# A change to a kernel

A Trainium2 kernel in Tile for eight cores. Each change is traced through the code before it is run; then its result is given, and at the end why.

## The inputs

From the reference program:

~~~python
kernel_name = 'mk_macaron_d1_jaxref_r4_af0282'
~~~

The reference program's inputs, by name, type and shape, before any split over the cores:

~~~text
L0_attn_X: bfloat16 [4, 512, 512]
L0_attn_ln_w: bfloat16 [512]
L0_attn_ln_b: bfloat16 [512]
L0_attn_W_in: bfloat16 [512, 1536]
L0_attn_W_out: bfloat16 [512, 512]
L0_ffn_gate_w: bfloat16 [512, 64]
L0_ffn_bias: bfloat16 [64]
L0_ffn_w_gate: bfloat16 [64, 512, 192]
L0_ffn_w_up: bfloat16 [64, 512, 192]
L0_ffn_w_down: bfloat16 [64, 192, 512]
L0_ffn_ws_gate: bfloat16 [512, 192]
L0_ffn_ws_up: bfloat16 [512, 192]
L0_ffn_ws_down: bfloat16 [192, 512]
~~~

## The kernel

This version passes the check below.

~~~python
import numpy as np
import concourse.bass as bass
from concourse import mybir
from concourse.kernels.custom_comms.operand import DstId, remote_transfer
from concourse.libnrt import (
    TRN2_NUM_CORES_PER_NODE,
    PhysicalAddress,
    get_dma_mask_from_physical,
    logical_to_physical_core_id,
)
A = mybir.AluOpType
AF = mybir.ActivationFunctionType
AX = mybir.AxisListType
BF = mybir.dt.bfloat16
F32 = mybir.dt.float32
F16 = mybir.dt.float16
I32 = mybir.dt.int32
U32 = mybir.dt.uint32
ALL = [list(range(8))]
M8 = ("core_a", "core_b", "hbm")
def input_shard_spec():
    return {
        "L0_attn_X": (("core_a", "core_b"), "hbm", None),
        "L0_ffn_w_gate": (M8, None, None),
        "L0_ffn_w_up": (M8, None, None),
        "L0_ffn_w_down": (M8, None, None),
    }
def _consts():
    p = np.arange(128)
    ident = np.eye(128)
    upper = (p[:, None] < p[None, :]).astype(np.float64)
    ones = np.ones((128, 128))
    i = np.arange(16)
    tok = (1 + 2 * p[:, None, None] + (256 * (i // 2) + i % 2)[None, :, None] + np.zeros((1, 1, 8))).reshape(128, 128)
    S = np.zeros((128, 8, 8, 12))
    for hi in range(12):
        for e in range(8):
            for lo in range(8):
                S[hi * 8 + e, lo, lo, hi] = 1
    S = S.reshape(128, 768)
    diag = np.zeros((128, 8))
    for hi in range(12):
        for e in range(8):
            diag[hi * 8 + e, e] = 1
    return np.concatenate([ident, upper, ones, tok, S, diag], 1).astype(np.float16)
def _rope():
    inv = 1.0 / 10000.0 ** (np.arange(0, 16, 2) / 16.0)
    ang = np.arange(512)[:, None] * inv[None, :]
    cos = np.repeat(np.cos(ang), 2, axis=1)
    sin = np.stack([-np.sin(ang), np.sin(ang)], axis=-1).reshape(512, 16)
    tab = np.concatenate([cos, sin], 1)
    return np.concatenate([tab, tab / np.sqrt(32.0)], 0).astype(np.float32)
def _partners():
    plans = []
    for slot in range(2):
        phys = [logical_to_physical_core_id(lg, slot, trn_type="TRN2") for lg in range(TRN2_NUM_CORES_PER_NODE)]
        plans.append({phys[lg]: phys[lg ^ 1] for lg in range(TRN2_NUM_CORES_PER_NODE)})
    assert plans[0] == plans[1]
    for a, b in plans[0].items():
        assert a // 8 == b // 8 and get_dma_mask_from_physical(a, b) == 0xFFFF
    return plans[0]
def _pair_swap(tc, dst, src, stream):
    partner = _partners()
    with tc.collective(replica_groups=ALL, shared_outs=[dst], sems=2, stream=stream) as cc:
        passed = cc.remote_sem_update_broadcast(cc.sems[1]).ins
        for arm in tc.SwitchCoreId([mybir.EngineType.Pool], n=TRN2_NUM_CORES_PER_NODE):
            pa = PhysicalAddress.from_phys(partner[arm.pa.phys])
            cc.remote_dma_fused([remote_transfer(dst_ids=[DstId(rid=pa.rid, pnc=pa.pnc)], dma_engine_mask=0xFFFF,
                                                 remote_sem=cc.sems[0].sem, src=src, dst=dst)])
        cc.wait_inc(cc.sems[0], 16, acquire=[dst])
        cc.wait_inc(cc.sems[1], passed.remote_sem_inc(), acquire=[dst])
def kernel(tc, ins, outs):
    nc = tc.nc
    X = ins["L0_attn_X"].rearrange("b s d -> (b s) d")
    out = outs[0].rearrange("b s d -> (b s) d")
    pid = nc.partition_id()
    cst_d = nc.inline_tensor(_consts(), name="cst_tab")
    identb_d = nc.inline_tensor(np.eye(128).astype(mybir.dt.np(BF)), name="identb_tab")
    rope_d = nc.inline_tensor(_rope(), name="rope_tab")
    with (
        tc.manual_schedule(engines={mybir.EngineType.SP, mybir.EngineType.Pool, mybir.EngineType.DVE}),
        tc.sbuf_pool(name="w", bufs=1) as wp,
        tc.sbuf_pool(name="act", bufs=1) as ap,
        tc.sbuf_pool(name="work", bufs=2) as wk,
        tc.tile_pool(name="dram", bufs=1, space=bass.MemoryType.DRAM) as dp,
    ):
        x0b = ap.tile([128, 2, 512], BF, name="x0b")
        xv = X.rearrange("(p t) d -> p t d", t=2)
        identb = wp.tile([128, 128], BF, name="identb")
        nc.sync.dma_start(out=x0b[:, 0], in_=xv[:, 0])
        nc.scalar.dma_start(out=x0b[:, 1], in_=xv[:, 1])
        nc.sync.dma_start(out=identb[:], in_=identb_d[:, :])
        cst = wp.tile([128, 4 * 128 + 768 + 8], F16, name="cst")
        nc.scalar.dma_start(out=cst[:], in_=cst_d[:, :])
        ident = cst[:, 0:128]
        upper = cst[:, 128:256]
        ones = cst[:, 256:384]
        tokc = cst[:, 384:512]
        Ssel = cst[0:96, 512:1280].rearrange("p (l s) -> p l s", l=8)
        diag = cst[0:96, 1280:1288]
        gw = wp.tile([128, 4, 64], BF, name="gw")
        nc.sync.dma_start(out=gw[:], in_=ins["L0_ffn_gate_w"].rearrange("(p c) e -> p c e", c=4))
        biasb = wp.tile([128, 64], BF, name="biasb")
        nc.sync.dma_start(out=biasb[:], in_=ins["L0_ffn_bias"][:].unsqueeze(0).broadcast_to([128, 64]))
        wsg = wp.tile([128, 4, 192], BF, name="wsg")
        wsu = wp.tile([128, 4, 192], BF, name="wsu")
        wsd = wp.tile([96, 2, 512], BF, name="wsd")
        nc.sync.dma_start(out=wsg[:], in_=ins["L0_ffn_ws_gate"].rearrange("(p c) f -> p c f", c=4))
        nc.sync.dma_start(out=wsu[:], in_=ins["L0_ffn_ws_up"].rearrange("(p c) f -> p c f", c=4))
        nc.sync.dma_start(out=wsd[:], in_=ins["L0_ffn_ws_down"].rearrange("(p c) d -> p c d", c=2))
        lnwb = wp.tile([128, 2, 4], BF, name="lnwb")
        nc.sync.dma_start(out=lnwb[:, 0], in_=ins["L0_attn_ln_w"].rearrange("(p c) -> p c", c=4))
        nc.sync.dma_start(out=lnwb[:, 1], in_=ins["L0_attn_ln_b"].rearrange("(p c) -> p c", c=4))
        wg = [wp.tile([128, 4, 192], BF, name=f"wg{e}") for e in range(8)]
        wu = [wp.tile([128, 4, 192], BF, name=f"wu{e}") for e in range(8)]
        wd = [wp.tile([96, 2, 512], BF, name=f"wd{e}") for e in range(8)]
        wgv = ins["L0_ffn_w_gate"].rearrange("e (p c) f -> e p c f", c=4)
        wuv = ins["L0_ffn_w_up"].rearrange("e (p c) f -> e p c f", c=4)
        wdv = ins["L0_ffn_w_down"].rearrange("e (p c) d -> e p c d", c=2)
        zt = wp.tile([128, 512], F16, name="zt")
        nc.gpsimd.memset(zt[:], 0.0)
        ybuf = {f: dp.tile([2240, 512], F16, name=f"y{f}") for f in "12"}
        paced = []
        def load(out, in_, pace=5, after=None):
            d = nc.sync.dma_start(out=out, in_=in_)
            if after is not None:
                tc.add_manual_dep(d.ins, after.ins.name, mybir.DependencyInfo(mybir.DependencyClass.Sync, mybir.DependencyReason.DATA), reason="hold back")
            if pace:
                if len(paced) >= pace:
                    tc.add_manual_dep(d.ins, paced[-pace], mybir.DependencyInfo(mybir.DependencyClass.Sync, mybir.DependencyReason.DATA), reason="pace")
                paced.append(d.ins.name)
        def load_expert(e, after=None):
            pace = 5 if e else 0
            load(wg[e][:], wgv[e], pace, after)
            load(wu[e][:], wuv[e], pace)
            load(wd[e][:], wdv[e], pace)
        def zero(f, h):
            y = ybuf[f]
            load(y[256 * h:256 * h + 256].rearrange("(p q) d -> p q d", q=2), zt[:].unsqueeze(1).broadcast_to([128, 2, 512]), 4)
            if h == 7:
                load(y[2048:2240].rearrange("(p q) d -> p q d", q=2), zt[0:96].unsqueeze(1).broadcast_to([96, 2, 512]), 4)
        load_expert(0)
        win = wp.tile([128, 4, 1536], BF, name="win")
        wout = wp.tile([128, 4, 512], BF, name="wout")
        ropeK = wp.tile([128, 2, 32], F32, name="ropeK")
        Qm = wp.tile([128, 4, 4, 256], F16, name="Qm")
        ropeQ = wp.tile([128, 2, 32], F32, name="ropeQ")
        def load_win(k, after):
            load(win[:, :, k * 512:(k + 1) * 512], ins["L0_attn_W_in"].rearrange("(p c) f -> p c f", c=4)[:, :, k * 512:(k + 1) * 512], after=after)
        def load_attn(after):
            load(ropeK[:], rope_d[bass.ds((pid % 2) * 256, 256), :].rearrange("(p t) f -> p t f", t=2))
            load(ropeQ[:], rope_d[bass.ds((pid % 2) * 256 + 512, 256), :].rearrange("(p t) f -> p t f", t=2))
            load_win(0, after)
            load_win(2, None)
            wv = ins["L0_attn_W_out"].rearrange("(c p) d -> p c d", p=128)
            for h in range(2):
                load(wout[:, 2 * h:2 * h + 2], wv[:, 2 * h:2 * h + 2])
        iotaHi = wp.tile([128, 1, 12, 8], F16, name="iotaHi")
        iotaLo = wp.tile([128, 8, 128], F16, name="iotaLo")
        dumi = wp.tile([96, 8], F32, name="dumi")
        mhalf = wp.tile([128, 4], F32, name="mhalf")
        nc.vector.memset(mhalf[:], -0.5)
        bias = wp.tile([128, 1, 64], F32, name="bias")
        bmin = wp.tile([128, 1], F32, name="bmin")
        lnw = wp.tile([128, 2, 4], F32, name="lnw")
        dum = wp.tile([1, 4], F32, name="dum")
        nc.vector.memset(dum[:], 0.0)
        def table(func, dep=None):
            nc.scalar.activation(dum[0:1, 1:2], dum[0:1, 0:1] if dep is None else dep, func, scale=0.0)
        table(AF.Silu)
        v3 = lambda a: a.rearrange("p (g e) -> p g e", e=8)
        class Front:
            def __init__(f, tag):
                f.tag = tag
                f.raw = tag == "1"
                if f.raw:
                    f.lgs = wk.tile([128, 2, 64], F32, name="lgs", tag="lgs")
                    f.csum = wk.tile([128, 64], F32, name="csum", tag="csum")
                f.xh = ap.tile([128, 2, 512], F16, name="xh" + tag, tag="xh")
                f.th = wk.tile([128, 2, 64], F32, name="th", tag="th")
                f.st = wk.tile([128, 2, 6], F32, name="st" + tag, tag="st")
                f.mv = ap.tile([128, 2, 2], F32, name="mv" + tag, tag="mv")
                f.ve = ap.tile([128, 2], F32, name="ve" + tag, tag="ve")
                f.rs = ap.tile([128, 2], F32, name="rs" + tag, tag="rs")
                f.xT = ap.tile([128, 4, 256], F16, name="xT" + tag, tag="xT")
                f.sb = wk.tile([128, 2, 64], F32, name="sb", tag="sb")
                f.g8 = wk.tile([128, 16, 8], F32, name="g8", tag="g8")
                f.gs = wk.tile([128, 2, 8], F32, name="gs", tag="gs")
                f.gm8 = wk.tile([128, 2, 8], F32, name="gm8", tag="gm8")
                f.tmp = wk.tile([128, 2, 64], F32, name="tmp", tag="tmp")
                f.t8 = wk.tile([128, 2, 8], F32, name="t8", tag="t8")
                f.mk = wk.tile([128, 8, 2, 8], F16, name="mk", tag="mk")
                f.mki = None
            def raw_logits(f):
                xr = ap.tile([128, 4, 256], BF, name="xr")
                with tc.psum_pool(name="psR", bufs=2) as ps:
                    for t in range(2):
                        pt = ps.tile([128, 4, 128], BF, name="ptr", tag="ptr")
                        for c in range(4):
                            nc.tensor.transpose(pt[:, c], x0b[:, t, c::4], identb[:])
                        nc.scalar.copy(xr[:, :, t * 128:(t + 1) * 128], pt[:])
                    lg = ps.tile([128, 2, 64], F32, name="lg", tag="lg", bufs=1)
                    cs = ps.tile([128, 64], F32, name="cs", tag="cs", bufs=1)
                    for c in range(4):
                        nc.tensor.matmul(cs[:], lhsT=ones, rhs=gw[:, c], start=(c == 0), stop=(c == 3))
                    nc.scalar.activation(f.csum[:], cs[:], AF.Copy, scale=-0.5)
                    for t in range(2):
                        for c in range(4):
                            nc.tensor.matmul(lg[:, t], lhsT=xr[:, c, t * 128:(t + 1) * 128], rhs=gw[:, c], start=(c == 0), stop=(c == 3))
                    nc.scalar.activation(f.lgs[:], lg[:], AF.Copy, scale=0.5)
            def stats(f, x, t):
                nc.vector.bn_stats(f.st[:, t], x)
                nc.vector.bn_aggr(f.mv[:, t], f.st[:, t])
                nc.vector.tensor_scalar(f.ve[:, t:t + 1], f.mv[:, t, 1:2], 1e-5, None, op0=A.add)
                nc.gpsimd.tensor_tensor(f.rs[:, t:t + 1], in0=f.ve[:, t:t + 1], in1=mhalf[:, 0:1], op=A.pow)
            def raw_tanh(f, t):
                nc.vector.scalar_tensor_tensor(f.lgs[:, t], in0=f.csum[:], scalar=f.mv[:, t, 0:1], in1=f.lgs[:, t], op0=A.mult, op1=A.add)
                nc.scalar.activation(f.th[:, t], f.lgs[:, t], AF.Tanh, scale=f.rs[:, t:t + 1])
            def rows(f, x, t):
                nc.vector.tensor_scalar(f.xh[:, t], x, f.mv[:, t, 0:1], f.rs[:, t:t + 1], op0=A.subtract, op1=A.mult)
            def xpose(f, ps, t, tag):
                pt = ps.tile([128, 4, 128], F16, name="pt", tag=tag)
                for c in range(4):
                    nc.tensor.transpose(pt[:, c], f.xh[:, t, c::4], ident)
                nc.scalar.copy(f.xT[:, :, t * 128:(t + 1) * 128], pt[:])
            def logits(f, lg, t):
                for c in range(4):
                    nc.tensor.matmul(lg, lhsT=f.xT[:, c, t * 128:(t + 1) * 128], rhs=gw[:, c], start=(c == 0), stop=(c == 3))
            def gate1(f, t):
                nc.vector.scalar_tensor_tensor(f.sb[:, t], in0=f.th[:, t], scalar=0.5, in1=bias[:, 0], op0=A.mult, op1=A.add)
                for g in range(8):
                    nc.vector.max(f.g8[:, 8 * t + g], f.sb[:, t, 8 * g:8 * g + 8])
            def gate2(f, ts):
                for t in ts:
                    nc.vector.tensor_tensor(f.gs[:, t], in0=f.g8[:, 8 * t:8 * t + 8, 0], in1=f.g8[:, 8 * t:8 * t + 8, 1], op=A.add)
                for t in ts:
                    nc.vector.max(f.gm8[:, t], f.gs[:, t])
                for t in ts:
                    nc.vector.scalar_tensor_tensor(v3(f.tmp[:, t]), in0=f.gs[:, t].unsqueeze(2).broadcast_to([128, 8, 8]), scalar=f.gm8[:, t, 3:4],
                                                   in1=v3(f.sb[:, t]), op0=A.is_ge, op1=A.mult)
                for t in ts:
                    nc.vector.max(f.t8[:, t], f.tmp[:, t])
                for t in ts:
                    f.mki = nc.vector.tensor_scalar(f.mk[:, :, t], v3(f.tmp[:, t]), f.t8[:, t, 5:6], None, op0=A.is_ge)
        def front1():
            f = Front("1")
            f.raw_logits()
            for t in range(2):
                f.stats(x0b[:, t], t)
            for t in range(2):
                f.raw_tanh(t)
            for t in range(2):
                f.rows(x0b[:, t], t)
            nc.vector.tensor_reduce(bmin[:], biasb[:], axis=AX.X, op=A.min)
            nc.vector.tensor_scalar(bias[:, 0], biasb[:], bmin[:, 0:1], 1.5, op0=A.subtract, op1=A.add)
            nc.vector.tensor_copy(lnw[:], lnwb[:])
            nc.gpsimd.iota(iotaHi[:], pattern=[[0, 1], [1, 12], [0, 8]], base=0, channel_multiplier=0, allow_small_or_imprecise_dtypes=True)
            nc.gpsimd.iota(iotaLo[:], pattern=[[1, 8], [0, 128]], base=0, channel_multiplier=0, allow_small_or_imprecise_dtypes=True)
            nc.gpsimd.iota(dumi[:], pattern=[[0, 4], [96, 2]], base=2049, channel_multiplier=1, allow_small_or_imprecise_dtypes=True)
            with tc.psum_pool(name="psA", bufs=2) as ps:
                for t in range(2):
                    f.xpose(ps, t, "pt")
            for t in range(2):
                f.gate1(t)
            f.gate2(range(2))
            return f
        def ffn(x, tag, f, hook=lambda ps, x, t: None):
            with tc.psum_pool(name="psG" + tag, bufs=1) as psG:
                return ffn_(x, tag, f, psG, hook)
        def ffn_(x, tag, f, psG, hook):
            raw = f.raw
            xh, xT, th, tmp, t8, mk, mki = f.xh, f.xT, f.th, f.tmp, f.t8, f.mk, f.mki
            xg = dp.tile([2048, 512], F16, name="xg" + tag)
            rcm = ap.tile([128, 8, 2, 8], F16, name="rcm" + tag, tag="rcm")
            rcw = ap.tile([128, 8, 2, 8], F16, name="rcw" + tag, tag="rcw")
            hs = ap.tile([96, 2, 256], F16, name="hs" + tag, tag="hs")
            if True:
                sg_ = wk.tile([128, 2, 64], F32, name="s", tag="s")
                wm = wk.tile([128, 2, 64], F32, name="wm", tag="wm")
                ws = wk.tile([128, 2], F32, name="wsum", tag="wsum")
                wr = wk.tile([128, 2], F32, name="wr", tag="wr")
                ww_ = wk.tile([128, 8, 2, 8], F16, name="wsnd", tag="wsnd")
                xgt = [xg[:].rearrange("(R p t) d -> t R p d", p=128, t=2)[t] for t in range(2)]
                with tc.collective(replica_groups=ALL, shared_outs=[*xgt, rcm[:], rcw[:]], sems=4, stream="xg") as cc:
                    got = []
                    def rows(t):
                        inc = cc.remote_dma_broadcast_einops(xgt[t], xh[:, t], remote_sem=cc.sems[t], repeat="R p f -> S R p f")
                        got.append((cc.sems[t], inc, xgt[t]))
                    def route(k, dst, src):
                        inc = cc.remote_dma_broadcast_einops(
                            dst[:].rearrange("p R t e -> p R (t e)"), src[:].rearrange("p S t e -> p S (t e)"),
                            remote_sem=cc.sems[k], rearrange="R p S f -> S p R f")
                        got.append((cc.sems[k], inc, dst[:]))
                    rows(0)
                    nc.gpsimd.tensor_scalar(sg_[:], th[:], 0.5, 0.5, op0=A.mult, op1=A.add)
                    for t in range(2):
                        nc.vector.scalar_tensor_tensor(wm[:, t], in0=tmp[:, t], scalar=t8[:, t, 5:6], in1=sg_[:, t], op0=A.is_ge, op1=A.mult, accum_out=ws[:, t:t + 1])
                    nc.vector.reciprocal(wr[:], ws[:])
                    for t in range(2):
                        nc.vector.tensor_scalar(ww_[:, :, t], v3(wm[:, t]), wr[:, t:t + 1], 1.25, op0=A.mult, op1=A.mult)
                    route(2, rcm, mk)
                    rows(1)
                    route(3, rcw, ww_)
                    for sem, inc, dst in got:
                        cc.wait_inc(sem, inc, acquire=[dst])
                if raw:
                    load_expert(1, mki)
                    for h in range(8):
                        zero("1", h)
                    for e in range(2, 8):
                        load_expert(e)
                sgs = wk.tile([96, 2, 256], F16, name="sgs", tag="sgs")
                psgs = []
                for c2 in range(2):
                    psg = psG.tile([96, 2, 256], F32, name="psg", tag=f"py{c2}")
                    for gi, w in enumerate((wsg, wsu)):
                        for c in range(4):
                            nc.tensor.matmul(psg[:, gi], lhsT=w[:, c, c2::2], rhs=xT[:, c], start=(c == 0), stop=(c == 3))
                    nc.scalar.activation(sgs[:, c2], psg[:, 0], AF.Silu)
                    psgs.append(psg)
            Mi = rcm[:].rearrange("p R t e -> p (R t) e")
            M0 = rcm[:, :, 0]
            idx = ap.tile([96, 8], I32, name="idx" + tag, tag="idx")
            sidx = ap.tile([96, 8], I32, name="sidx" + tag, tag="sidx")
            wsl = ap.tile([96, 8], F32, name="wsl" + tag, tag="wsl")
            y = ybuf[tag]
            yr = ap.tile([128, 2, 8, 512], F16, name="yr" + tag, tag="yr0")
            x1 = ap.tile([128, 2, 512], F32 if raw else BF, name="x1" + tag)
            with (tc.psum_pool(name="psE" + tag, bufs=2) as ps,
                  tc.manual_schedule(engines={mybir.EngineType.PE})):
                def junk(n, lhsT, rhs):
                    jt = ps.tile([128, 512], F32, name="junk", tag="po")
                    for _ in range(n):
                        nc.tensor.matmul(jt[0:lhsT.shape[1]], lhsT=lhsT, rhs=rhs, start=True, stop=True)
                Ms = wk.tile([128, 8, 1, 8], F16, name="Ms", tag="Ms")
                nc.vector.tensor_tensor(Ms[:, :, 0], in0=M0, in1=rcm[:, :, 1], op=A.add)
                pos = ps.tile([128, 8, 2, 8], F32, name="pos", tag="gu")
                nc.tensor.matmul(pos[:], lhsT=upper, rhs=Ms[:].broadcast_to([128, 8, 2, 8]), start=True, stop=False, skip_group_check=True)
                nc.tensor.matmul(pos[:, :, 1], lhsT=ident, rhs=M0, start=False, stop=False, skip_group_check=True)
                for j in range(7):
                    nc.tensor.matmul(pos[:, j + 1:8], lhsT=ones, rhs=Ms[:, j:j + 1].broadcast_to([128, 7 - j, 2, 8]),
                                     start=False, stop=(j == 6), skip_group_check=True)
                junk(5, ident, cst[:, 0:512])
                mt = wk.tile([128, 1, 128], F16, name="mt", tag="mt")
                nc.vector.tensor_tensor(mt[:, 0].rearrange("p (i e) -> p i e", e=8), in0=Mi, in1=tokc.rearrange("p (i e) -> p i e", e=8), op=A.mult)
                ww = rcw[:].rearrange("p R t e -> p (R t e)").unsqueeze(1)
                posf = pos[:].rearrange("p R t e -> p (R t e)")
                hi16 = wk.tile([128, 1, 128], mybir.dt.int16, name="hi16", tag="hi16")
                nc.vector.tensor_scalar(hi16[:, 0], posf, -3.5, 0.125, op0=A.add, op1=A.mult)
                lo16 = wk.tile([128, 1, 128], F16, name="lo16", tag="lo16")
                hv = hi16[:, 0].rearrange("p (i o e) -> p i o e", o=1, e=8)
                Am, Bm, Bv, Bw = ([wk.tile(sh, F16, name=f"{nm}{h}", tag=f"{nm}{h}", bufs=1) for h in range(2)]
                                  for nm, sh in (("Am", [128, 8, 12, 8]), ("Bm", [128, 8, 64]), ("Bv", [128, 8, 64]), ("Bw", [128, 8, 64])))
                nc.vector.scalar_tensor_tensor(lo16[:, 0], in0=hi16[:, 0], scalar=-8.0, in1=posf, op0=A.mult, op1=A.add)
                def cols(h):
                    return slice(64 * h, 64 * h + 64)
                for h in range(2):
                    if h == 0:
                        nc.vector.tensor_tensor(Am[h][:], in0=hv[:, 0:8].broadcast_to([128, 8, 12, 8]), in1=iotaHi[:].broadcast_to([128, 8, 12, 8]), op=A.is_equal)
                    nc.vector.tensor_tensor(Bm[h][:], in0=lo16[:, :, cols(h)].broadcast_to([128, 8, 64]), in1=iotaLo[:, :, cols(h)], op=A.is_equal)
                    nc.vector.tensor_tensor(Bv[h][:], in0=Bm[h][:], in1=mt[:, :, cols(h)].broadcast_to([128, 8, 64]), op=A.mult)
                nc.vector.tensor_tensor(Am[1][:], in0=hv[:, 8:16].broadcast_to([128, 8, 12, 8]), in1=iotaHi[:].broadcast_to([128, 8, 12, 8]), op=A.is_equal)
                for h in range(2):
                    nc.vector.tensor_tensor(Bw[h][:], in0=Bm[h][:], in1=ww[:, :, cols(h)].broadcast_to([128, 8, 64]), op=A.mult)
                for c2 in range(2):
                    nc.vector.scalar_tensor_tensor(hs[:, c2], in0=psgs[c2][:, 1], scalar=0.5, in1=sgs[:, c2], op0=A.mult, op1=A.mult)
                def slots1(B):
                    D = ps.tile([96, 8, 8], F32, name="D", tag="gu")
                    for i in range(16):
                        if i == 8 and B is Bv:
                            junk(2, ident, cst[:, 0:512])
                        nc.tensor.matmul(D[:], lhsT=Am[i // 8][:, i % 8].rearrange("p h e -> p (h e)"), rhs=B[i // 8][:, :, (i % 8) * 8:(i % 8) * 8 + 8], start=(i == 0), stop=(i == 15))
                    Dm = wk.tile([96, 8, 8], F16, name="Dm", tag="Dm")
                    nc.vector.tensor_tensor(Dm[:], in0=D[:], in1=diag.unsqueeze(1).broadcast_to([96, 8, 8]), op=A.mult)
                    return Dm
                def slots2(Dm):
                    ST = ps.tile([96, 8], F32, name="ST", tag="pte")
                    for l in range(8):
                        nc.tensor.matmul(ST[:], lhsT=Ssel[:, l], rhs=Dm[:, l, :], start=(l == 0), stop=(l == 7))
                    return ST
                Dv = slots1(Bv)
                Dw = slots1(Bw)
                ST = slots2(Dv)
                nc.vector.tensor_scalar(idx[:], ST[:], -1.0, 0.0, op0=A.add, op1=A.max)
                ST16 = wk.tile([96, 8], F16, name="ST16", tag="ST16")
                nc.vector.tensor_copy(ST16[:], ST[:])
                STw = slots2(Dw)
                nc.vector.tensor_copy(wsl[:], STw[:])
                dup = wk.tile([96, 7, 96], F16, name="dup", tag="dup", bufs=1)
                for e0, e1 in ((0, 4), (4, 7)):
                    R = ps.tile([96, e1 - e0, 96], F32, name="R", tag="po")
                    for e in range(e0, e1):
                        nc.tensor.matmul(R[:, e - e0], lhsT=ST16[:, e + 1:e + 2].broadcast_to([96, 96]), rhs=ident[0:96, 0:96], start=True, stop=True)
                    nc.vector.tensor_tensor(dup[:, e0:e1], in0=R[:], in1=ST16[:, e0:e1].unsqueeze(2).broadcast_to([96, e1 - e0, 96]), op=A.is_equal)
                nd = wk.tile([96, 8], F32, name="nd", tag="nd")
                nc.vector.memset(nd[:, 7:8], 0.0)
                nc.vector.tensor_reduce(nd[:, 0:7], dup[:], axis=AX.X, op=A.add)
                emp = wk.tile([96, 8], F32, name="emp", tag="emp")
                nc.vector.scalar_tensor_tensor(nd[:], in0=nd[:], scalar=0.0, in1=ST16[:], op0=A.is_equal, op1=A.mult)
                nc.vector.scalar_tensor_tensor(emp[:], in0=nd[:], scalar=0.0, in1=dumi[:], op0=A.is_equal, op1=A.mult)
                nc.vector.scalar_tensor_tensor(sidx[:], in0=nd[:], scalar=-1.0, in1=emp[:], op0=A.add, op1=A.add)
                ges = []
                for e in range(8):
                    ge = wk.tile([96, 512], F16, name="ge", tag="ge", bufs=8)
                    nc.gpsimd.indirect_dma_start(ge[:], None, xg[:], bass.IndirectOffsetOnAxis(ap=idx[:, e:e + 1].bitcast(U32), axis=0))
                    ges.append(ge)
                xes, hTs, oes, scat = {}, {}, {}, []
                def trans(e):
                    pt = ps.tile([128, 4, 96], F16, name="pte", tag="pte")
                    for c in range(4):
                        nc.tensor.transpose(pt[:, c], ges[e][:, c::4], ident[0:96, 0:96])
                    xes[e] = wk.tile([128, 4, 96], F16, name="xe", tag="xe", bufs=3)
                    nc.vector.tensor_copy(xes[e][:], pt[:])
                def up(e):
                    gu = ps.tile([96, 4, 96], F32, name="gu", tag="gu")
                    for gi, w in enumerate((wg, wu)):
                        for c2 in range(2):
                            for c in range(4):
                                nc.tensor.matmul(gu[:, gi * 2 + c2], lhsT=w[e][:, c, c2::2], rhs=xes[e][:, c], start=(c == 0), stop=(c == 3))
                    sg = wk.tile([96, 2, 96], F16, name="sg", tag="sg", bufs=3)
                    nc.scalar.activation(sg[:], gu[:, 0:2], AF.Silu)
                    hTs[e] = wk.tile([96, 2, 96], F16, name="hT", tag="hT", bufs=3)
                    nc.vector.tensor_tensor(hTs[e][:], in0=gu[:, 2:4], in1=sg[:], op=A.mult)
                def back(e):
                    po = ps.tile([96, 512], F32, name="po", tag="po")
                    for c2 in range(2):
                        nc.tensor.matmul(po[:], lhsT=hTs[e][:, c2], rhs=wd[e][:, c2], start=(c2 == 0), stop=(c2 == 1))
                    oe = wk.tile([96, 512], F16, name="oe", tag="oe", bufs=4)
                    if e == 0:
                        nc.scalar.activation(oe[:], po[:], AF.Copy, scale=wsl[:, e:e + 1])
                    else:
                        ow = wk.tile([96, 512], F16, name="ow", tag="ow")
                        nc.scalar.activation(ow[:], po[:], AF.Copy, scale=wsl[:, e:e + 1])
                        pm = ps.tile([96, 512], F32, name="pm", tag="po")
                        nc.tensor.matmul(pm[:], lhsT=dup[:, e - 1], rhs=oes[e - 1][:], start=True, stop=True)
                        nc.vector.tensor_tensor(oe[:], in0=pm[:], in1=ow[:], op=A.add)
                    oes[e] = oe
                    d = nc.gpsimd.indirect_dma_start(y[:], bass.IndirectOffsetOnAxis(ap=sidx[:, e:e + 1].bitcast(U32), axis=0), oe[:], None, compute_op=A.add)
                    if e >= 1:
                        tc.declare_no_dep(d.ins, scat[-1], reason="neighbouring experts write distinct rows")
                    if e >= 2:
                        tc.add_manual_dep(d.ins, scat[-2], mybir.DependencyInfo(mybir.DependencyClass.Sync, mybir.DependencyReason.DATA), reason="same rows")
                    scat.append(d.ins.name)
                    if raw and e == 3:
                        load_win(1, d)
                    if raw and e == 7:
                        load_attn(d)
                pys = []
                for t in range(2):
                    py = psG.tile([128, 512], F32, name=f"py{t}", tag=f"py{t}")
                    for c2 in range(2):
                        nc.tensor.matmul(py[:], lhsT=hs[:, c2, t * 128:(t + 1) * 128], rhs=wsd[:, c2], start=(c2 == 0), stop=False)
                    pys.append(py)
                junk(7, ident, cst[:, 0:512])
                trans(0)
                trans(1)
                up(0)
                for e in range(8):
                    if e + 2 < 8:
                        trans(e + 2)
                    if e + 1 < 8:
                        up(e + 1)
                    back(e)
                if raw:
                    m = nc.vector.memset(Qm[:], 0.0)
                    tc.add_manual_dep(m.ins, scat[-1], mybir.DependencyInfo(mybir.DependencyClass.Sync, mybir.DependencyReason.DATA), reason="hold back")
                junk(20, oes[7][:, 0:128], oes[7][:])
                with tc.collective(replica_groups=ALL, shared_outs=[yr[:]], sems=2, stream="y") as cc:
                    sends = []
                    for t in range(2):
                        src = y[0:2048].rearrange("(S p t) d -> t p S d", p=128, t=2)[t]
                        inc = cc.remote_dma_broadcast_einops(yr[:, t], src, remote_sem=cc.sems[t], rearrange="R p S f -> S p R f")
                        sends.append((cc.sems[t], inc, yr[:, t]))
                    for sem, inc, dst in sends:
                        cc.wait_inc(sem, inc, acquire=[dst])
                for t in range(2):
                    for R in range(8):
                        nc.tensor.matmul(pys[t][:], lhsT=ident, rhs=yr[:, t, R], start=False, stop=(R == 7))
                    nc.vector.tensor_tensor(x1[:, t], in0=pys[t][:], in1=x[:, t], op=A.add)
                    hook(ps, x1, t)
            return x1, yr[:, 1, 7]
        class Norm:
            def __init__(n):
                n.st = ap.tile([128, 2, 6], F32, name="sta")
                n.mv = ap.tile([128, 2, 2], F32, name="mva")
                n.vv = ap.tile([128, 2, 2], F32, name="vva")
                n.r2 = ap.tile([128, 2, 2], F32, name="r2a")
                n.z2 = ap.tile([128, 2, 512], F16, name="z2")
                n.xaT = ap.tile([128, 2, 4, 128], F16, name="xaT")
            def hook(n, ps, x, t):
                if t == 1:
                    n.trans(ps, "gu", 0, ())
                n.norm(x, t)
            def trans(n, ps, tag, t, dve):
                pt = ps.tile([128, 4, 128], F16, name="pt", tag=tag)
                for c in range(4):
                    nc.tensor.transpose(pt[:, c], n.z2[:, t, c::4], ident)
                for c in range(4):
                    if c in dve:
                        nc.vector.tensor_scalar(n.xaT[:, t, c], pt[:, c], lnw[:, 0, c:c + 1], lnw[:, 1, c:c + 1], op0=A.mult, op1=A.add)
                    else:
                        nc.scalar.activation(n.xaT[:, t, c], pt[:, c], AF.Identity, scale=lnw[:, 0, c:c + 1], bias=lnw[:, 1, c:c + 1])
            def norm(n, x, t):
                if t == 0:
                    table(AF.Exp, x[0:1, 0, 0:1])
                nc.vector.bn_stats(n.st[:, t], x[:, t])
                nc.vector.bn_aggr(n.mv[:, t], n.st[:, t])
                nc.vector.tensor_scalar(n.vv[:, t, 0:1], n.mv[:, t, 1:2], 1.0 + 1e-5, 1e-10, op0=A.mult, op1=A.add)
                nc.vector.tensor_scalar(n.vv[:, t, 1:2], n.mv[:, t, 1:2], 1e-5, None, op0=A.add)
                nc.gpsimd.tensor_tensor(n.r2[:, t], in0=n.vv[:, t], in1=mhalf[:, 0:2], op=A.pow)
                nc.vector.tensor_scalar(n.z2[:, t], x[:, t], n.mv[:, t, 0:1], n.r2[:, t, 0:1], op0=A.subtract, op1=A.mult)
        def attn(x, n):
            return attn_(x, n, ap)
        def attn_(x, n, tp):
            mv, r2, z2 = n.mv, n.r2, n.z2
            xz = tp.tile([128, 512], F32, name="xz")
            xzp = tp.tile([128, 2, 2, 512], BF, name="xzp")
            xaT = n.xaT
            KT = tp.tile([128, 2, 4, 256], F16, name="KT")
            V = tp.tile([128, 2, 2, 16, 33], F16, name="V")
            nc.gpsimd.memset(V[:, 0, :, :, 32:33], 1.0)
            ctx = tp.tile([128, 2, 16, 32], F16, name="ctx")
            nmx = tp.tile([128, 32], F32, name="nmx")
            x2 = ap.tile([128, 2, 512], F32, name="x2")
            units = [(ch, qt, j) for qt in range(2) for ch in range(4) for j in range(4)]
            with tc.psum_pool(name="psF", bufs=2) as ps, tc.manual_schedule(engines={mybir.EngineType.PE}):
                ab = tp.tile([128, 2, 2], F32, name="ab")
                for t in range(2):
                    nc.gpsimd.tensor_scalar(ab[:, t, 0:1], r2[:, t, 1:2], 1.0, None, op0=A.add)
                    nc.gpsimd.tensor_scalar(ab[:, t, 1:2], r2[:, t, 1:2], mv[:, t, 0:1], -1.0, op0=A.mult, op1=A.mult)
                    nc.gpsimd.tensor_scalar(xz[:], x[:, t], ab[:, t, 0:1], ab[:, t, 1:2], op0=A.mult, op1=A.add)
                    nc.gpsimd.tensor_copy(xzp[:, t, 0], xz[:])
                    nc.gpsimd.tensor_tensor(xzp[:, t, 1], in0=xz[:], in1=xzp[:, t, 0], op=A.subtract)
                def big(name):
                    return ps.tile([128, 512], F32, name=name, tag="big", bufs=3)
                def proj(lh, k, name):
                    pq = big(name)
                    for c in range(4):
                        nc.tensor.matmul(pq[:], lhsT=lh[:, c], rhs=win[:, c, k * 512:(k + 1) * 512], start=(c == 0), stop=(c == 3))
                    return pq
                def rope1(src, tab, scale=1.0):
                    q16 = wk.tile([128, 16, 32], F16, name="q16", tag="q16", bufs=3)
                    sv = src[:].rearrange("p (h d) -> p h d", d=32)
                    ta = wk.tile([128, 16, 16], F32, name="ta", tag="ta")
                    tb = wk.tile([128, 16, 16], F32, name="tb", tag="tb")
                    nc.vector.tensor_tensor(ta[:], in0=sv[:, :, 0:16], in1=tab[:, 0:16].unsqueeze(1).broadcast_to([128, 16, 16]), op=A.mult)
                    for k in range(2):
                        nc.vector.tensor_tensor(tb[:, :, k::2], in0=sv[:, :, 1 - k:16:2], in1=tab[:, 16 + k:32:2].unsqueeze(1).broadcast_to([128, 16, 8]), op=A.mult)
                    nc.scalar.activation(q16[:, :, 16:32], sv[:, :, 16:32], AF.Copy, scale=scale)
                    nc.vector.tensor_tensor(q16[:, :, 0:16], in0=ta[:], in1=tb[:], op=A.add)
                    return q16
                def rope2(q16, t, isq):
                    pt = ps.tile([128, 4, 128], F16, name="ptq", tag="st")
                    for c in range(4):
                        nc.tensor.transpose(pt[:, c], q16[:, 4 * c:4 * c + 4].rearrange("p h d -> p (h d)"), ident)
                    if isq:
                        for j in range(4):
                            r = slice(32 * j, 32 * j + 32)
                            if t:
                                nc.scalar.copy(Qm[r, :, j, t * 128:(t + 1) * 128], pt[r])
                            else:
                                nc.vector.tensor_copy(Qm[r, :, j, t * 128:(t + 1) * 128], pt[r])
                    else:
                        nc.scalar.copy(KT[:, 0, :, t * 128:(t + 1) * 128], pt[:])
                def val(t):
                    pv = proj(xaT[:, t], 2, "pv")
                    nc.scalar.copy(V[:, 0, t, :, 0:32], pv[:].rearrange("p (h d) -> p h d", d=32))
                Ps, PTs, dgs, pvs = {}, {}, {}, {}
                def stage_s(u):
                    ch, qt, j = units[u]
                    sm = big("sm")
                    nc.tensor.matmul(sm[:], lhsT=Qm[:, ch, j, qt * 128:(qt + 1) * 128], rhs=KT[:, :, ch], start=True, stop=True)
                    nc.vector.reduce_max(nmx[:, u:u + 1], sm[:], axis=AX.X, negate=True)
                    if u % 2 or u >= 28:
                        Ps[u] = wk.tile([128, 4, 128], F16, name="P", tag="P", bufs=3)
                        nc.scalar.activation(Ps[u][:].rearrange("p a b -> p (a b)"), sm[:], AF.Exp, bias=nmx[:, u:u + 1])
                    else:
                        dgs[u] = wk.tile([128, 1, 128], F16, name="dg", tag="dg", bufs=4)
                        nc.gpsimd.tensor_scalar(dgs[u][:, 0], ident, nmx[:, u:u + 1], None, op0=A.mult)
                def stage_t(u, dve=False):
                    ch, qt, j = units[u]
                    PTs[u] = wk.tile([128, 4, 128], F16, name="PT", tag="PT", bufs=5)
                    if u % 2 or u >= 28:
                        pt = ps.tile([128, 4, 128], F16, name="pT", tag="st")
                        for kt in range(4):
                            nc.tensor.transpose(pt[:, kt], Ps[u][:, kt], ident)
                        if dve:
                            nc.vector.tensor_copy(PTs[u][:], pt[:])
                        else:
                            nc.scalar.copy(PTs[u][:], pt[:])
                        return
                    sT = ps.tile([128, 4, 128], F32, name="sT", tag="st")
                    for kt in range(4):
                        nc.tensor.matmul(sT[:, kt], lhsT=KT[:, kt // 2, ch, (kt % 2) * 128:(kt % 2) * 128 + 128], rhs=Qm[:, ch, j, qt * 128:(qt + 1) * 128],
                                         start=(kt == 0), stop=False, skip_group_check=True)
                    nc.tensor.matmul(sT[:], lhsT=ones, rhs=dgs[u][:].broadcast_to([128, 4, 128]), start=False, stop=True, skip_group_check=True)
                    nc.scalar.activation(PTs[u][:], sT[:], AF.Exp)
                def stage_v(u):
                    ch, qt, j = units[u]
                    if j == 0:
                        pvs[0] = ps.tile([128, 4, 33], F32, name="pvo", tag="pvo", bufs=2)
                    pv = pvs[0]
                    for kt in range(4):
                        nc.tensor.matmul(pv[:, j], lhsT=PTs[u][:, kt], rhs=V[:, kt // 2, kt % 2, 4 * ch + j], start=(kt == 0), stop=(kt == 3))
                    if j == 3:
                        rc = wk.tile([128, 4], F32, name="rc", tag="rc")
                        nc.vector.reciprocal(rc[:], pv[:, :, 32])
                        nc.vector.tensor_tensor(ctx[:, qt, 4 * ch:4 * ch + 4], in0=pv[:, :, 0:32], in1=rc[:].unsqueeze(2).broadcast_to([128, 4, 32]), op=A.mult)
                poos = {}
                def outproj(t, c):
                    if c == 0:
                        poos[t] = ps.tile([128, 512], F32, name="poo", tag="poo", bufs=1)
                        for k in range(2):
                            nc.tensor.matmul(poos[t][:], lhsT=identb[:], rhs=xzp[:, t, k], start=(k == 0), stop=False)
                    pt = ps.tile([128, 128], F16, name="ptc", tag="st")
                    nc.tensor.transpose(pt[:], ctx[:, t, 4 * c:4 * c + 4].rearrange("p h d -> p (h d)"), ident)
                    cT = wk.tile([128, 128], F16, name="cT", tag="cT")
                    nc.vector.tensor_copy(cT[:], pt[:])
                    return cT
                def outproj_b(t, c, cT):
                    nc.tensor.matmul(poos[t][:], lhsT=cT[:], rhs=wout[:, c], start=False, stop=(c == 3))
                def qk(t, k):
                    q = k == 0
                    return rope1(proj(xaT[:, t], k, "pq"), (ropeQ if q else ropeK)[:, t], float(1.0 / np.sqrt(32.0)) if q else 1.0)
                fl = lambda a: a.rearrange("p c k -> p (c k)")
                fv = lambda a: a.rearrange("p t h d -> p (t h d)")
                k0 = qk(0, 1)
                pq = proj(xaT[:, 0], 0, "pq")
                n.trans(ps, "st", 1, (0, 1, 2, 3))
                q0 = rope1(pq, ropeQ[:, 0], float(1.0 / np.sqrt(32.0)))
                k1 = qk(1, 1)
                rope2(k0, 0, False)
                val(0)
                q1 = qk(1, 0)
                rope2(k1, 1, False)
                _pair_swap(tc, fl(KT[:, 1]), fl(KT[:, 0]), "pk")
                rope2(q0, 0, True)
                val(1)
                _pair_swap(tc, fv(V[:, 1]), fv(V[:, 0]), "pv")
                rope2(q1, 1, True)
                f = Front("2")
                def fill(n):
                    jt = big("junk")
                    for _ in range(n):
                        nc.tensor.matmul(jt[:], lhsT=ident, rhs=KT[:, :, 0], start=True, stop=True)
                cT = {}
                starts = {10: (0, 0), 14: (0, 1), 18: (0, 2), 22: (0, 3), 28: (1, 0), 30: (1, 1)}
                for i in range(32):
                    stage_s(i)
                    if i == 4:
                        nc.vector.tensor_scalar(zt[0:1, 0:1], V[0:1, 1, 1, 15, 0:1], 0.0, None, op0=A.mult)
                        for h in range(8):
                            zero("2", h)
                    if i >= 3:
                            stage_t(i - 3, i >= 30)
                    if i >= 5:
                        stage_v(i - 5)
                    if i in starts:
                        cT[i] = outproj(*starts[i])
                    if i - 1 in starts:
                        outproj_b(*starts[i - 1], cT[i - 1])
                    if i == 24:
                        f.stats(poos[0][:], 0)
                        nc.scalar.copy(x2[:, 0], poos[0][:])
                    if i == 26:
                        f.rows(poos[0][:], 0)
                    if i == 29:
                        f.xpose(ps, 0, "st")
                stage_v(27)
                stage_t(29, True)
                stage_t(30, True)
                stage_v(28)
                stage_t(31, True)
                table(AF.Silu, Ps[31][0:1, 0, 0:1])
                stage_v(29)
                c2 = outproj(1, 2)
                stage_v(30)
                stage_v(31)
                outproj_b(1, 2, c2)
                lg = big("lg")
                f.logits(lg[:, 0:64], 0)
                tc.keep_in_program_order(nc.scalar.activation(f.th[:, 0], lg[:, 0:64], AF.Tanh, scale=0.5))
                fill(1)
                c3 = outproj(1, 3)
                fill(1)
                outproj_b(1, 3, c3)
                f.stats(poos[1][:], 1)
                nc.scalar.copy(x2[:, 1], poos[1][:])
                f.gate1(0)
                f.rows(poos[1][:], 1)
                fill(8)
                f.xpose(ps, 1, "st")
                f.gate2([0])
                fill(2)
                lg = big("lg")
                f.logits(lg[:, 0:64], 1)
                nc.scalar.activation(f.th[:, 1], lg[:, 0:64], AF.Tanh, scale=0.5)
                f.gate1(1)
                f.gate2([1])
            return x2, f
        n = Norm()
        x1, yrlast = ffn(x0b, "1", front1(), n.hook)
        x2, front2 = attn(x1, n)
        x3, _ = ffn(x2, "2", front2)
        if True:
            fins = ap.tile([128, 2, 8, 512], BF, name="fins")
            ov = out.rearrange("(R p t) d -> p R t d", p=128, t=2)
            for t in range(2):
                fin = fins[:, t]
                with tc.collective(replica_groups=ALL, shared_outs=[fin], sems=1, stream=f"fin{t}") as cc:
                    (recv,) = cc.sems
                    inc = cc.remote_dma_broadcast_einops(fin, x3[:, t], remote_sem=recv, repeat="R p f -> S p R f")
                    cc.wait_inc(recv, inc, acquire=[fin])
                (nc.sync if t else nc.scalar).dma_start(out=ov[:, :, t], in_=fin)
~~~

## The check

Each version is built for the chip and then run in the instruction-level simulator with its race detector on. The run must end, and the outputs must be finite and agree with the reference within bounds. A version can fail by a data race, a semaphore race, a deadlock, NaN or inf, wrong values, a read of memory that it has not written, or a refusal by the build. The simulator fills memory that was never written with NaN and refuses most reads of bytes that still belong to an earlier tile. Tile gives a tile its slot at its first write; tiles of one tag take their slots in the order in which the code first writes them, while other ready work may be reordered; a deadlock over slots is found when the kernel is built.

## Change 1, to the kernel above

~~~diff
--- before.py
+++ after.py
@@ -69,6 +69,22 @@
                                                  remote_sem=cc.sems[0].sem, src=src, dst=dst)])
         cc.wait_inc(cc.sems[0], 16, acquire=[dst])
         cc.wait_inc(cc.sems[1], passed.remote_sem_inc(), acquire=[dst])
+def _to_first(tc, dst, src, stream):
+    with tc.collective(replica_groups=ALL, shared_outs=dst, sems=3, stream=stream) as cc:
+        passed = cc.remote_sem_update_broadcast(cc.sems[2]).ins
+        for t in range(2):
+            for arm in tc.SwitchCoreId([mybir.EngineType.Pool], n=2 * TRN2_NUM_CORES_PER_NODE):
+                r = arm.logical % 8
+                chip = [logical_to_physical_core_id(arm.logical - r + k, arm.node_id_4, trn_type="TRN2") for k in range(8)]
+                assert chip[r] == arm.pa.phys
+                masks = [get_dma_mask_from_physical(p, chip[0]) for p in chip]
+                if r:
+                    pa = PhysicalAddress.from_phys(chip[0])
+                    cc.remote_dma_fused([remote_transfer(dst_ids=[DstId(rid=pa.rid, pnc=pa.pnc)], dma_engine_mask=masks[r],
+                                                         remote_sem=cc.sems[t].sem, src=src[t], dst=dst[t][:, r])])
+                else:
+                    cc.wait_inc(cc.sems[t], sum(bin(m).count("1") for m in masks[1:]), acquire=[dst[t]])
+        cc.wait_inc(cc.sems[2], passed.remote_sem_inc(), acquire=dst)
 def kernel(tc, ins, outs):
     nc = tc.nc
     X = ins["L0_attn_X"].rearrange("b s d -> (b s) d")
@@ -706,9 +722,7 @@
             fins = ap.tile([128, 2, 8, 512], BF, name="fins")
             ov = out.rearrange("(R p t) d -> p R t d", p=128, t=2)
             for t in range(2):
-                fin = fins[:, t]
-                with tc.collective(replica_groups=ALL, shared_outs=[fin], sems=1, stream=f"fin{t}") as cc:
-                    (recv,) = cc.sems
-                    inc = cc.remote_dma_broadcast_einops(fin, x3[:, t], remote_sem=recv, repeat="R p f -> S p R f")
-                    cc.wait_inc(recv, inc, acquire=[fin])
-                (nc.sync if t else nc.scalar).dma_start(out=ov[:, :, t], in_=fin)
+                nc.scalar.dma_start(out=ov[:, 0, t], in_=x3[:, t])
+            _to_first(tc, [fins[:, t] for t in range(2)], [x3[:, t] for t in range(2)], "fin")
+            for t in range(2):
+                (nc.sync if t else nc.scalar).dma_start(out=ov[:, 1:8, t], in_=fins[:, t, 1:8])
~~~

### Trace

1. The hunks, in order.
 - Hunk 1 adds `_to_first`, a collective with `sems=3` over `shared_outs=dst`. It has two passes of a Pool `SwitchCoreId` with 256 arms. Each arm either sends one [128, 512] block into `dst[t][:, r]` or waits on `cc.sems[t]`. A last wait is on `cc.sems[2]`.
 - Hunk 2 removes the two broadcasts of `x3[:, t]` with their `recv` waits and `acquire=[fin]`. It adds two ScalarE-queue stores of `x3[:, t]` into `ov[:, 0, t]`, the call with stream "fin", and two stores of `fins[:, t, 1:8]` into `ov[:, 1:8, t]`.
 - No PSUM bank, pool tag or tile size changes; `fins` keeps [128, 2, 8, 512] BF.

2. Shapes and dtypes. `x1 = ap.tile([128, 2, 512], F32 if raw else BF, ...)`, and the second call uses `Front("2")`, whose `raw` is False, so `x3` is BF. `x3[:, t]` is [128, 512] BF and `ov[:, 0, t]` is a [128, 512] view of the output. The old store took BF `fins` into `ov` on the same SP and ACT queues, so the output dtype matches BF and no cast appears. `dst[t][:, r]` is [128, 512] BF out of [128, 8, 512]. `fins[:, t, 1:8]` is [128, 7, 512] and `ov[:, 1:8, t]` is the same. The row map is `(R p t)`: R = 0 takes core 0's rows and R = r takes core r's, as the old `R p f -> S p R f` placed them. On core 0 the mapping is right.

3. Own-row stores. Does `nc.scalar.dma_start(out=ov[:, 0, t], in_=x3[:, t])` read before x3 is complete? The writer is `nc.vector.tensor_tensor(x1[:, t], in0=pys[t][:], in1=x[:, t], op=A.add)`, visible to Tile as a tile write, so a semaphore is generated. Later sends only read `x3`, so the store and the sends are both readers. The stores into `ov[:, 0]` and `ov[:, 1:8]` touch disjoint rows. These accesses are ordered.

4. The arms by hand, first chip.
 - Arm logical 0: r = 0, no send. It waits on `sems[0]` for the number of set bits in masks[1..7], and in the second pass on `sems[1]`.
 - Arm logical 1: r = 1, `chip[0]` is the destination; it sends `src[0]` to `fins[:, 0, 1]` on core 0, with `masks[1]`.
 - Arm logical 4: the same, to slot 4.
 - Arm logical 7: the same, to slot 7.
 With 0xFFFF masks the sum is 7 × 16 = 112. `_pair_swap` pairs a 0xFFFF mask with a wait of 16, so the count is one per engine in the mask. The wait uses the same `masks` list as the sends, so a narrower mask changes both sides alike. The Trainium skill's DMA page says only the full increment proves that the data has landed, and all seven full increments are demanded here. `sems[0]` and `sems[1]` are separate, so pass 1 cannot satisfy pass 0.

5. Could the waits form a cycle? Core 0 issues `remote_sem_update_broadcast(cc.sems[2])` before either arm, so it is not held behind its own waits. Cores 1 to 7 issue the same broadcast, then two sends, then wait on `sems[2]`. Core 0 waits for senders that wait for nothing from core 0 except readiness. No cycle is visible. `wait_inc` is traced in 32 arms per pass; whether its expected value is per arm or accumulates over the trace is not printed. The arm for logical 0 is the first of those traced, so with 0xFFFF masks its own count is 112 either way on the first pass. The helper attributes `arm.logical` and `arm.node_id_4` are also not printed; an `assert` checks that they agree with `arm.pa.phys`.

6. Waits removed with the broadcast blocks. Each old block had `cc.wait_inc(recv, inc, acquire=[fin])` on every core, and every core received eight blocks. In the new code, which line on core 3 writes `fins`? `rows` and `route` write other tiles; the first collectives write `xgt`, `rcm`, `rcw` and `yr`. The only writer of `fins` is the send, whose destination is always `chip[0]`. On cores 1 to 7 no byte of `fins` is ever written. On core 0 slot 0 is unwritten too, but `fins[:, t, 1:8]` skips it.

7. Is the read of `fins` limited to core 0? The line is `(nc.sync if t else nc.scalar).dma_start(out=ov[:, 1:8, t], in_=fins[:, t, 1:8])`. It stands after the `_to_first` call, outside any `SwitchCoreId` arm, and no condition on `pid` surrounds it. All eight cores execute it. On core 3 the trip t = 0 reads [128, 7, 512] BF, 7168 bytes per partition, and t = 1 reads as much again.
 `cc.wait_inc(cc.sems[2], passed.remote_sem_inc(), acquire=dst)` declares the range acquired on those cores, so the build has a nominal producer. It only counts semaphore broadcasts and carries no data. Unwritten SBUF in the simulator holds NaN, or the range belongs to an earlier occupant.

8. What those cores output. Core 3 writes its own rows into `ov[:, 0]`, which is core 0's row block, and unwritten bytes into the other seven. Only core 0 ends with a correct tensor. Which cores' outputs the check compares is not printed; `_to_first` fits a scheme where only the first core's copy is used. Even then, the stores on cores 1 to 7 remain reads of memory that no line writes, which the check names as a failure.

9. Data race on core 0. The senders write `fins` on core 0 remotely; the stores there follow the arm waits on Pool and then the `sems[2]` wait with `acquire=dst`. Pool meets them in program order, and the store depends on the last acquire, so it comes after 112 on both semaphores. Core 0's part closes with `cc.wait_inc(cc.sems[t], sum(...), acquire=[dst[t]])`.

10. Weighing. The data path to core 0 adds up in shape, count and order. The certain fact is that on seven of eight cores the final stores read `fins` with no writer, on every schedule. This is met at those stores, before the comparison. A pass remains possible if only core 0's output counts and a plain DMA copy of unwritten bytes is tolerated. The forecast is a failure by a read of never-written memory, with real doubt.

Verdict before the run: it reads memory that it has not written, or goes out of bounds (chance of passing: 40 in 100).

### Result

The version read memory that it had not written, or went out of bounds.

~~~text
concourse.bass_interp.WorkerFailure: Worker process crashed during simulation: 2 (exit code 1), 3 (exit code 1), 5 (exit code 1), 6 (exit code 1), 7 (exit code 1)
Worker 2 raised RuntimeError: Attempt to read data for sbuf tensor fins_2656 (id: 348) accessed memory that's uninitialized
(The other workers' errors are in this exception's `raised`, and on stderr.)
~~~

## Trying a fix

Steps 6 and 7 found this fault. Worker 2 reads uninitialized `fins_2656` through the unconditional store of `fins[:, t, 1:8]`; workers 3, 5, 6 and 7 are also listed as crashed. The repair must confine that store to the receiving core, `arm.logical % 8 == 0`, keeping the gather.

~~~diff
--- before.py
+++ after.py
@@ -725,4 +725,6 @@
                 nc.scalar.dma_start(out=ov[:, 0, t], in_=x3[:, t])
             _to_first(tc, [fins[:, t] for t in range(2)], [x3[:, t] for t in range(2)], "fin")
-            for t in range(2):
-                (nc.sync if t else nc.scalar).dma_start(out=ov[:, 1:8, t], in_=fins[:, t, 1:8])
+            for arm in tc.SwitchCoreId([mybir.EngineType.Pool], n=2 * TRN2_NUM_CORES_PER_NODE):
+                if arm.logical % 8 == 0:
+                    for t in range(2):
+                        nc.gpsimd.dma_start(out=ov[:, 1:8, t], in_=fins[:, t, 1:8])
~~~

Only the core whose slots 1 to 7 were filled now reads `fins`, after the joined counts and the `sems[2]` count. The Pool queue matches the engine of the switch, and the store needs no cast. The remaining risks are ordinary DMAs inside switch arms outside a collective, and a check that also examines the outputs of cores 1 to 7, where seven row blocks stay unwritten. A pass is somewhat more likely than not. Chance of passing: 62 in 100.

The patched version passed the check.

The run confirms that confining the `fins` stores to the `r == 0` cores removes the refused read; it was not run on a chip. The patch cures the fault and keeps the gather to core 0. It gives up the split of these stores over the SP and ACT queues. Cores 1 to 7 still store their own rows into `ov[:, 0, t]`, core 0's block of their own outputs; the check passed with this.

## Why change 1 failed

The deciding rule, in the check and the message, is that uninitialized memory may not be read. Before the change, `remote_dma_broadcast_einops` filled `fins` on all eight cores, which made the unconditional store sound.

No wait replaces that. Here `cc.wait_inc` executes nothing; it makes later users of `acquire=` wait for a count. The counts on `sems[0]` and `sems[1]` are announced only in the `r == 0` arms, and the join pads the other arms up, so elsewhere the store becomes ready with no data behind it.

On a chip (not run) the failing code leaves core 0's result intact while the others store leftover bytes, so likely only the checker objects.

The trace in hindsight. The forecast was right. Steps 6 and 7 decided it.

False words: step 1, "or waits on `cc.sems[t]`" and "A last wait is on `cc.sems[2]`", if read as waits that Pool runs; step 4, "It waits on `sems[0]`"; step 5, "then wait on `sems[2]`"; step 9, "the stores there follow the arm waits on Pool". `wait_inc` here holds no engine; the stores that use the acquired `fins` wait. Step 5's "Core 0 waits for senders" holds of core 0's stores, and step 9's "Pool meets them in program order" rests on the same false picture. Step 5 is right that core 0's broadcast is not held behind its own waits and that there is no cycle. Step 9's "after 112 on both semaphores" holds only for full masks; the store on core 0 is still ordered after its own data.

Recounted and correct: 7 × 16 = 112 (for full masks), 7 × 512 × 2 = 7168 bytes, and 32 arms with r = 0 out of 256.

Step 5's per-arm doubt is closed by the join rule. Step 10's doubt about a tolerated DMA copy is settled by the message. Step 8's unprinted comparison is answered by the patched version, which passes although cores 1 to 7 leave seven row blocks unwritten: likely only core 0's output counts. No second fault showed.

To carry over. When a broadcast to all cores becomes a send to one core, list every later read of the receive buffer and ask, core by core, which line writes those bytes. A `wait_inc` padded at the join supplies a count but no data.
